# A change to a kernel

A Trainium2 kernel in raw Bass. Each change is traced through the code before it is run; then its result is given, and at the end why.

## The inputs

From the reference program:

~~~python
kernel_name = 'mk_gnn_preln_d1_gnn_r8_5bf8d1'
_drawn_inputs = setup_inputs
def setup_inputs(seed: int=0):
    np.random.seed(seed)
    _w = jnp.asarray
    def _rec_inputs():
        import jax
        import jax.numpy as jnp
        _gk = jax.random.key(seed)
        x = -0.000202 + 1 * jax.random.normal(jax.random.fold_in(_gk, 1), (12500, 128), jnp.float32)
        src = jax.random.randint(jax.random.fold_in(_gk, 2), (400000,), 0, 12500, jnp.int32)
        dst = jnp.minimum((12500 * jax.random.uniform(jax.random.fold_in(_gk, 3), (400000,)) ** 2.0).astype(jnp.int32), 99999)
        _o = jnp.argsort(dst, stable=True)
        src = src[_o]
        dst = dst[_o]
        edge_attr_64 = 0.000155561 + 1.00019 * jax.random.normal(jax.random.fold_in(_gk, 11), (400000, 64), jnp.float32)
        return (x, src, dst, edge_attr_64)
    x, src, dst, edge_attr_64 = _rec_inputs()
    def _L0_gnn_setup():
        import jax, jax.numpy as jnp
        import numpy as np
        N_NODES, N_EDGES = (6250, 75000)
        NODE_DIM, EDGE_DIM = (128, 64)
        H, HD = (4, 32)
        key = jax.random.key(seed)
        k = jax.random.split(key, 6)
        node_features = jax.random.normal(k[0], (N_NODES, NODE_DIM), jnp.float32)
        edge_indices = jax.random.randint(k[1], (2, N_EDGES), 0, N_NODES, jnp.int32)
        edge_features = jax.random.normal(k[2], (N_EDGES, EDGE_DIM), jnp.float32)
        W_node = jax.random.normal(k[3], (H * HD, NODE_DIM), jnp.float32) / np.sqrt(NODE_DIM).astype(np.float32)
        W_edge = jax.random.normal(k[4], (H * HD, EDGE_DIM), jnp.float32) / np.sqrt(EDGE_DIM).astype(np.float32)
        a = jax.random.normal(k[5], (H, 3 * HD), jnp.float32)
        return {'node_features': node_features, 'edge_indices': edge_indices, 'edge_features': edge_features, 'W_node': W_node, 'W_edge': W_edge, 'a': a}
    _L0_gnn_all = _L0_gnn_setup()
    _L0_gnn_in = {k: v for k, v in _L0_gnn_all.items() if k in ('W_node', 'W_edge', 'a')}
    del _L0_gnn_all
    return {'x': x, 'src': src, 'dst': dst, 'edge_attr_64': edge_attr_64, 'L0_gnn_W_node': _L0_gnn_in['W_node'], 'L0_gnn_W_edge': _L0_gnn_in['W_edge'], 'L0_gnn_a': _L0_gnn_in['a']}
def setup_inputs(seed=0):
    import zlib
    import numpy as np
    out = dict(_drawn_inputs(seed))
    spreads = {}
    factors = {}
    for name, (base, spread) in spreads.items():
        noise = np.random.default_rng([zlib.crc32(name.encode()), seed]).standard_normal(out[name].shape)
        drawn = base * np.exp(spread * noise) if base else spread * noise
        out[name] = jnp.asarray(drawn.astype(out[name].dtype))
    for name, factor in factors.items():
        out[name] = (out[name] * factor).astype(out[name].dtype)
    return out
~~~

## The kernel

This version passes the check below. Parts that the changes do not touch are left out, as marked.

~~~python
from contextlib import ExitStack
import concourse.bass as bass
from concourse import mybir
F32 = mybir.dt.float32
BF16 = mybir.dt.bfloat16
I32 = mybir.dt.int32
ALU = mybir.AluOpType
ACT = mybir.ActivationFunctionType
AX_X = mybir.AxisListType.X
P = 128
CHUNK = 25
SLOTS = CHUNK + 1
GROUP = 7
OUT_GROUP = 14
EPS = 1e-5
SLOPE = 0.2
ZERO_PARTS = 10
def gnn_kernel(nc, x, src, dst_runs, dst, heads, run_edges, feats, w_node, w_node_t, w_edge, a_cols, out):
    E, N, D = dst.shape[0] * dst.shape[1], out.shape[0], out.shape[1]
    H = 4
    HD = D // H
    FE = w_edge.shape[1]
    RUN = E // P
    T = RUN // CHUNK
    PAIRS = SLOTS // 2
    KT = N // P
    HW = HD + 1
    W = H * HW
    RW = W + H
    HEADS, HEAD = dst.shape
    QT = HEADS // P
    NG, NO = KT // GROUP, KT // OUT_GROUP
    assert HEADS == QT * P and RUN == T * CHUNK and T % 2 == 1 and N == KT * P and KT % (2 * GROUP) == 0
    table = nc.dram_tensor("table", (N, W), F32).ap()
    tgt_table = nc.dram_tensor("tgt_table", (N, H), F32).ap()
    first_edge = nc.dram_tensor("first_edge", (N, 1), I32).ap()
    seeds = nc.dram_tensor("seeds", (E + N, H), F32).ap()
    running = nc.dram_tensor("running", (E + P, RW), F32).ap()
# ... lines 39 to 41 left out
    seeds_v = seeds[0:E, :].rearrange("(p c) h -> p (c h)", p=P)
# ... lines 43 to 45 left out
    with ExitStack() as ctx:
        def sb(name, shape, dt=F32):
            return ctx.enter_context(nc.sbuf_tensor(name, shape, dt))
        def sem(name):
            return ctx.enter_context(nc.semaphore(name))
        wn = sb("wn", [P, D])
        we2 = sb("we2", [P, 2, FE])
        ac = sb("ac", [P, 3])
        ab = sb("ab", [P, 3, H])
        wc = sb("wc", [P, RW])
        wscore = sb("wscore", [P, 2, H])
        ident = sb("ident", [P, P])
        ones = sb("ones", [P, P])
        node_i = sb("node_i", [P, KT + 1], I32)
        node_id = sb("node_id", [P, KT + 1])
        group_i = sb("group_i", [P, GROUP, P], I32)
        group_id = sb("group_id", [P, GROUP, P])
# ... lines 63 to 70 left out
        half_id = sb("half_id", [P, KT])
# ... lines 72 to 91 left out
        re_i = sb("re_i", [P, 5], I32)
        re = sb("re", [P, 5])
        cont = sb("cont", [P, 1])
        tail_id = sb("tail_id", [P, 1])
        bt = sb("bt", [P, 4])
        rep = sb("rep", [P, 1])
        diag = sb("diag", [P, H, P])
        same = sb("same", [P, P])
        tail_next_i = sb("tail_next_i", [P, 1], I32)
# ... lines 101 to 127 left out
        zeros = terms[:, :, :, :].rearrange("p h w s -> p (h w s)")[:, 0:RUN * H // ZERO_PARTS]
        x_all = [rows[:, :, :, :].rearrange("p b c w -> p (b c w)")[:, 0:KT * D // 2],
                 fade_w[:, :, :, :, :].rearrange("p b h w s -> p (b h w s)")[:, 0:KT * D // 2]]
        def as_groups(buffer, width):
            return buffer[:, 0:2 * OUT_GROUP * width].rearrange("p (b k w) -> p b k w", b=2, k=OUT_GROUP)
# ... lines 133 to 138 left out
        run_spare_i = sb("run_spare_i", [P, 1], I32)
        run_spare = sb("run_spare", [P, 1])
# ... lines 141 to 147 left out
        banks = ctx.enter_context(nc.psum_tensor("banks", [P, 8, 512], F32))
        def pair(name):
            return [sem(f"{name}{b}") for b in range(2)]
        heads_in, weights_in, edges_in = sem("heads_in"), sem("weights_in"), sem("edges_in")
        zeros_set, seeds_zeroed = sem("zeros_set"), sem("seeds_zeroed")
        node_iota, ident_zero, ident_set, ones_set, ids_ready = sem("node_iota"), sem("ident_zero"), sem("ident_set"), sem("ones_set"), sem("ids_ready")
        cleared, spread_a, vectors, weights_ready = sem("cleared"), sem("spread_a"), sem("vectors"), sem("weights_ready")
        assert ZERO_PARTS < NG
        X_PARTS = [(0, 1), (1, KT // GROUP // 2)]
        x_part = [pair(f"x_part{n}_") for n in range(len(X_PARTS))]
        shifted, held = sem("shifted"), sem("held")
        located, pool_past, dve_past = sem("located"), sem("pool_past"), sem("dve_past")
        heads_moved, compared, pieces_summed, piece_ready, probe_in, probed = sem("heads_moved"), sem("compared"), sem("pieces_summed"), sem("piece_ready"), pair("probe_in"), sem("probed")
        x_stats, x_aggr, x_var, x_dev, x_rstd, x_normed = sem("x_stats"), sem("x_aggr"), sem("x_var"), sem("x_dev"), sem("x_rstd"), sem("x_normed")
        transposed, ht_ready, projected, tab_ready, table_out, tgt_kept = pair("transposed"), sem("ht_ready"), sem("projected"), sem("tab_ready"), pair("table_out"), sem("tgt_kept")
        tgt_out, node_step, nodes_placed, first_out = sem("tgt_out"), sem("node_step"), sem("nodes_placed"), sem("first_out")
        edge_step, tail_diag, tail_spread, same_ready, tail_ready, tail_end_in, tail_step = (
            sem("edge_step"), sem("tail_diag"), sem("tail_spread"), sem("same_ready"), sem("tail_ready"), sem("tail_end_in"), sem("tail_step"))
# ... lines 166 to 178 left out
            sem("last_staged"), pair("fin_in"), pair("xg_in"), sem("fin_step"), sem("fin_exp_in"), sem("fin_exp"), sem("fin_free"),
            sem("y_ready"), pair("y_out"))
        block = ctx.enter_context(nc.Block())
        def at_least(eng, s, value):
            if not (isinstance(value, int) and value <= 0):
                eng.wait_ge(s, value)
        def pairwise(eng, n, step, lagging=None, lag=1):
            def both(t, b, before):
                step(t, b, before)
                if lagging and not (isinstance(t, int) and t < lag):
                    if lag == 1:
                        lagging(t - 1, 1 - b, before if b else before - 1)
                    else:
                        lagging(t - 2, b, before - 1)
            peeled = 2 + n % 2
            for t in range(peeled):
                both(t, t % 2, t // 2)
            with eng.Fori(0, (n - peeled) // 2) as j:
                for i in range(2):
                    both(peeled + 2 * j + i, (peeled + i) % 2, (peeled + i) // 2 + j)
            if lagging:
                for t in range(n - lag, n):
                    lagging(t, t % 2, t // 2)
        assert NG % 2 == 0 and NO % 2 == 1
        @block.sync
        def _(sp):
            sp.dma_start(heads_i[:, :], heads).then_inc(heads_in, 16)
            sp.dma_start(wn[:, :], w_node).then_inc(weights_in, 16)
            sp.dma_start(wc[:, 0:W].rearrange("p (h w) -> p h w", h=H)[:, :, 0:HD],
                         w_node_t.rearrange("p (h w) -> p h w", h=H)).then_inc(weights_in, 16)
            for half in range(2):
                sp.dma_start(we2[:, half, :], w_edge).then_inc(weights_in, 16)
            sp.dma_start(ac[:, :], a_cols).then_inc(weights_in, 16)
            sp.dma_start(re_i[:, :], run_edges).then_inc(edges_in, 16)
            x_pairs = x_v.rearrange("p (a b n) -> p b a n", b=2, n=GROUP * D)
            x_to = [x_all[b].rearrange("p (a n) -> p a n", n=GROUP * D) for b in range(2)]
            for n, (i, j) in enumerate(X_PARTS):
                for b in range(2):
                    sp.dma_start(x_to[b][:, i:j, :], x_pairs[:, b, i:j, :]).then_inc(x_part[n][b], 16)
            def load_inputs(t, b):
                sp.dma_start(src_c[:, b, :], src[:, bass.ds(t * CHUNK, CHUNK)]).then_inc(src_in[b], 16)
                sp.dma_start(dst_c[:, b, :], dst_runs[:, bass.ds(t * CHUNK, SLOTS)]).then_inc(dstc_in[b], 16)
                sp.dma_start(feat_c[:, b, :, :].rearrange("p i e -> p (i e)"), feats[bass.ds(t * P, P), :]).then_inc(feat_in[b], 16)
            for b in range(2):
                load_inputs(b, b)
            sp.wait_ge(zeros_set, 1)
            with sp.Fori(0, ZERO_PARTS) as j:
                sp.wait_ge(piece_ready, j + (NG - ZERO_PARTS))
                sp.dma_start(seeds_v[:, bass.ds(j * (RUN * H // ZERO_PARTS), RUN * H // ZERO_PARTS)], zeros).then_inc(seeds_zeroed, 16)
            sp.wait_ge(tgt_kept, NG)
            sp.dma_start(tgt_table_v, tgt_all[:, :, :].rearrange("p k h -> p (k h)")).then_inc(tgt_out, 16)
            sp.wait_ge(located, 1)
            sp.dma_start(fe[0:P - 1, KT:KT + 1], fe[1:P, 0:1]).then_inc(shifted, 16)
            sp.wait_ge(nodes_placed, 1)
            sp.dma_start(first_edge_v, fe_i[:, :]).then_inc(first_out, 16)
            sp.wait_ge(run_seed_in, 16)
            for b in range(2):
                sp.wait_ge(seed_out[b], 16 * GROUP * NG // 2)
            sp.dma_start(seeds_v[:, 0:H], run_seed[:, :]).then_inc(seeds_ready, 16)
            sp.wait_ge(seeds_ready, 16)
            def store_running(t, b, before):
                sp.wait_ge(dump_ready, t + 1)
                sp.dma_start(running_v[:, bass.ds(t * (CHUNK * RW), CHUNK * RW)],
                             dump[:, b, :, :].rearrange("p c w -> p (c w)")).then_inc(dumped[b], 16)
            def load_chunk(t, b, before):
                at_least(sp, terms_ready, t - 1)
                if not isinstance(t, int) or t >= 2:
                    load_inputs(t, b)
                sp.dma_start(seed_c[:, b, :, :], seeds_v[:, bass.ds(t * (CHUNK * H), CHUNK * H)].rearrange("p (c h) -> p c h", h=H)).then_inc(seed_in[b], 16)
            pairwise(sp, T, load_chunk, store_running, lag=2)
            def load_x_again(g, b, before):
                at_least(sp, y_ready, g - 1)
                sp.dma_start(x_g[:, b, :, :], x_v[:, bass.ds(g * (OUT_GROUP * D), OUT_GROUP * D)].rearrange("p (k d) -> p k d", k=OUT_GROUP)).then_inc(xg_in[b], 16)
            def store_y(g, b, before):
                sp.wait_ge(y_ready, g + 1)
                sp.dma_start(out_v[:, bass.ds(g * (OUT_GROUP * D), OUT_GROUP * D)], y_g[:, b, :, :].rearrange("p k d -> p (k d)")).then_inc(y_out[b], 16)
            sp.wait_ge(terms_ready, T)
            pairwise(sp, NO, load_x_again, store_y, lag=2)
            sp.wait_ge(y_out[0], 16 * ((NO + 1) // 2))
            sp.wait_ge(y_out[1], 16 * (NO // 2))
        @block.gpsimd
        def _(pool):
            def gather(to, rows_of, idx):
                return pool.indirect_dma_start(to, None, rows_of, bass.IndirectOffsetOnAxis(ap=idx, axis=0))
            def scatter(rows_of, idx, values):
                return pool.indirect_dma_start(rows_of, bass.IndirectOffsetOnAxis(ap=idx, axis=0), values, None)
            pool.iota(node_i[:, :], pattern=[[1, KT + 1]], base=0, channel_multiplier=KT).then_inc(node_iota, 1)
            pool.iota(group_i[:, :, :], pattern=[[1, GROUP], [KT, P]], base=0, channel_multiplier=0).then_inc(node_iota, 1)
            pool.iota(run_spare_i[:, :], pattern=[[0, 1]], base=E, channel_multiplier=1).then_inc(node_iota, 1)
            pool.memset(ident[:, :], 0.0).then_inc(ident_zero, 1)
            pool.memset(ones[:, :], 1.0).then_inc(ones_set, 1)
            pool.wait_ge(ident_zero, 1)
            pool.affine_select(out=ident[:, :], in_=ident[:, :], compare_op=ALU.not_equal, fill=1.0, base=0,
                               pattern=[[-1, P]], channel_multiplier=1).then_inc(ident_set, 1)
            pool.memset(zeros, 0.0).then_inc(zeros_set, 1)
            def probe(s, b, before):
                at_least(pool, probed, GROUP * (s - 1))
                pool.wait_ge(piece_ready, s + 1)
                pool.sem_inc(pool_past, 1)
                for i in range(GROUP):
                    gather(probe_rows[b][:, i, :], dst, piece_i[:, b, i:i + 1]).then_inc(probe_in[b], 16)
            pairwise(pool, NG, probe)
            def place_seeds():
                pool.wait_ge(edges_in, 16)
                pool.wait_ge(tgt_out, 16)
                gather(run_seed[:, :], tgt_table, re_i[:, 0:1]).then_inc(run_seed_in, 16)
                pool.wait_ge(seeds_zeroed, 16 * ZERO_PARTS)
                def scatter_seeds(g, b, before):
                    pool.wait_ge(staged, 2 * g + 2)
                    pool.sem_inc(pool_past, 1)
                    for i in range(GROUP):
                        scatter(seeds, seed_idx[:, b, i:i + 1], seed_val[:, b, i, :]).then_inc(seed_out[b], 16)
                pairwise(pool, NG, scatter_seeds)
                pool.wait_ge(first_out, 16)
                pool.wait_ge(tail_ready, 1)
                gather(tail_end_i[:, :], first_edge, tail_next_i[:, :]).then_inc(tail_end_in, 16)
            for b in range(2):
                pool.wait_ge(table_out[b], 16 * NG // 2)
            def gather_chunk(t, b, before):
                pool.wait_ge(src_in[b], 16 * (before + 1))
                pool.sem_inc(pool_past, 1)
                for c in range(CHUNK):
                    gather(rows[:, b, c, :], table, src_c[:, b, c:c + 1]).then_inc(rows_in[b], 16)
            def gather_and_seed(t, b, before):
                gather_chunk(t, b, before)
                if isinstance(t, int) and t == 0:
                    place_seeds()
# ... lines 306 to 313 left out
            def gather_last(g, b, before):
                pool.wait_ge(last_staged, g + 1)
                at_least(pool, y_ready, g - 1)
                pool.sem_inc(pool_past, 1)
                for i in range(OUT_GROUP):
                    gather(fin_rows[:, b, i, :], running[0:E, :], last_idx[:, b, i:i + 1]).then_inc(fin_in[b], 16)
            pairwise(pool, NO, gather_last)
        @block.tensor
        def _(pe):
            pe.wait_ge(weights_in, 16 * 5)
            pe.wait_ge(spread_a, H)
            pe.matmul(banks[:, 7, 0:2 * H], wn[:, :], ab[:, 0:2, :].rearrange("p j h -> p (j h)"), start=True, stop=True).then_inc(vectors, 1)
            pe.matmul(banks[:, 7, 2 * H:3 * H], we2[:, :, :].rearrange("p a f -> p (a f)"), ab[:, 2, :], start=True, stop=True).then_inc(vectors, 1)
            pe.wait_ge(tail_diag, 1)
            pe.wait_ge(ones_set, 1)
            pe.matmul(banks[:, 6, 0:P], ones[:, :], diag[:, 0, :], start=True, stop=True).then_inc(tail_spread, 1)
            pe.wait_ge(ident_set, 1)
            pe.wait_ge(weights_ready, 3)
            pe.wait_ge(same_ready, 1)
            def sum_pieces(g, b, before):
                pe.wait_ge(compared, g + 1)
                at_least(pe, piece_ready, g)
                for i in range(GROUP):
                    for q in range(QT):
                        last = pe.matmul(banks[:, 7, i:i + 1], past[:, q, i, :], ones_b[:, :], start=(q == 0), stop=(q == QT - 1))
                last.then_inc(pieces_summed, 1)
            def project(g, b, before):
                pe.wait_ge(x_normed, g + 1)
                at_least(pe, ht_ready, 2 * g)
                for i in range(GROUP):
                    last = pe.transpose(banks[:, 2 * b + i // 4, (i % 4) * P:(i % 4 + 1) * P], xn[:, b, i, :], ident[:, :])
                last.then_inc(transposed[b], 1)
                pe.wait_ge(ht_ready, 2 * g + 2)
                at_least(pe, tab_ready, g)
                for i in range(GROUP):
                    last = pe.matmul(banks[:, 4 + i // 3, (i % 3) * RW:(i % 3 + 1) * RW], ht[:, i * P:(i + 1) * P], wc[:, :],
                                     start=True, stop=True)
                last.then_inc(projected, 1)
            pairwise(pe, NG, sum_pieces, project)
            pe.wait_ge(tab_ready, NG)
            def score_chunk(t, b, before):
                pe.wait_ge(feat_in[b], 16 * (before + 1))
                for i in range(PAIRS):
                    last = pe.matmul(banks[:, b, i * 2 * H:(i + 1) * 2 * H], feat_c[:, b, i, :],
                                     wscore[:, :, :].rearrange("p a h -> p (a h)"), start=True, stop=True)
                last.then_inc(scores_ready, 1)
            pairwise(pe, T, score_chunk)
            pe.wait_ge(gmax_diag, 1)
            pe.matmul(banks[:, 2, :], ones[:, :], diag[:, :, :].rearrange("p h q -> p (h q)"), start=True, stop=True).then_inc(gmax_spread, 1)
            pe.wait_ge(tail_scaled, 1)
            pe.matmul(banks[:, 3, 0:W], same[:, :], tail_s[:, :, :].rearrange("p h w -> p (h w)"), start=True, stop=True).then_inc(tail_sums, 1)
        @block.scalar
        def _(act):
            def count_piece(s, b, before):
                act.wait_ge(probe_in[b], 16 * GROUP * (before + 1))
                for i in range(GROUP):
                    at_least(act, probed, s * GROUP + i - 1)
                    act.activation(signs[:, (b + i) % 2, :], probe_rows[b][:, i, :], ACT.Sign, bias=half_id[:, bass.ds(s * GROUP + i, 1)], scale=-1.0,
                                   accum_out=below[:, bass.ds(s * GROUP + i, 1)]).then_inc(probed, 1)
            def deviation(g, b, before):
                act.wait_ge(x_var, g + 1)
                at_least(act, x_rstd, g - 1)
                act.activation(dev[:, b, :], var[:, :], ACT.Sqrt).then_inc(x_dev, 1)
            def relu(g, b, before):
                act.wait_ge(transposed[b], before + 1)
                at_least(act, projected, g)
                flat = banks[:, 2 * b:2 * b + 2, :].rearrange("p a n -> p (a n)")
                act.activation(ht[:, 0:4 * P], flat[:, 0:4 * P], ACT.Relu).then_inc(ht_ready, 1)
                act.activation(ht[:, 4 * P:GROUP * P], flat[:, 4 * P:GROUP * P], ACT.Relu).then_inc(ht_ready, 1)
            def take_rows(g, b, before):
                act.wait_ge(projected, g + 1)
                at_least(act, table_out[b], 16 * before)
                act.activation(tab[:, b, 0:GROUP - 1, :].rearrange("p (a i) w -> p a (i w)", i=3), banks[:, 4:6, 0:3 * RW], ACT.Copy)
                act.activation(tab[:, b, GROUP - 1, :], banks[:, 6, 0:RW], ACT.Copy).then_inc(tab_ready, 1)
                act.wait_ge(tab_ready, g + 1)
                act.activation(tgt_all[:, bass.ds(g * GROUP, GROUP), :], tab[:, b, :, W:RW], ACT.Copy).then_inc(tgt_kept, 1)
                act.dma_start(table_v[:, bass.ds(g * GROUP, GROUP), :], tab[:, b, :, 0:W]).then_inc(table_out[b], 16)
            def relu_and_count(g, b, before):
                relu(g, b, before)
                count_piece(g, b, before)
                take_rows(g, b, before)
            pairwise(act, NG, deviation, relu_and_count)
            act.wait_ge(nodes_placed, 3)
            act.wait_ge(tgt_kept, NG)
            def stage_seeds(g, b, before):
                at_least(act, seed_out[b], 16 * GROUP * before)
                act.activation(seed_idx[:, b, :], seed_at[:, bass.ds(g * GROUP, GROUP)], ACT.Copy).then_inc(staged, 1)
                act.activation(seed_val[:, b, :, :], tgt_all[:, bass.ds(g * GROUP, GROUP), :], ACT.Copy).then_inc(staged, 1)
            pairwise(act, NG, stage_seeds)
            def exps(t, b):
                act.wait_ge(expo_ready, t + 1)
                act.activation(expd[:, :, :, :], expo[:, :, :, :], ACT.Exp).then_inc(exps_ready, 1)
            def widen(t, b):
                act.wait_ge(fade_ready, t + 1)
                at_least(act, summed, t - 1)
                act.activation(fade_w[:, b, :, :, :], fade[:, b, :, None, :].to_broadcast([P, H, HW, SLOTS]), ACT.Copy).then_inc(fade_wide, 1)
            def carry(t, b):
                act.wait_ge(summed, t)
                act.activation(terms[:, :, :, 0], sums[:, 1 - b, :, :, CHUNK], ACT.Copy).then_inc(carried, 1)
            def empty(t, b, before):
                act.wait_ge(summed, t + 1)
                at_least(act, dumped[b], 16 * before)
                act.activation(dump[:, b, :, 0:W].rearrange("p c (h w) -> p h w c", h=H), sums[:, b, :, :, 1:SLOTS], ACT.Copy)
                act.activation(dump[:, b, :, W:RW].rearrange("p c h -> p h c"), top[:, b, :, 1:SLOTS], ACT.Copy).then_inc(dump_ready, 1)
            def weights(t, b, before):
                exps(t, b)
                widen(t, b)
                if not (isinstance(t, int) and t == 0):
                    carry(t, b)
# ... lines 423 to 425 left out
            def stage_last(g, b, before):
                at_least(act, fin_in[b], 16 * OUT_GROUP * before)
                act.activation(last_idx[:, b, :], last_at[:, bass.ds(g * OUT_GROUP, OUT_GROUP)], ACT.Copy).then_inc(last_staged, 1)
            def fin_exps(g, b, before):
                act.wait_ge(fin_exp_in, g + 1)
                act.activation(d1[:, :, :], fin_top[:, :, :], ACT.Exp, scale=-1.0).then_inc(fin_exp, 1)
            pairwise(act, NO, stage_last, fin_exps)
        @block.vector
        def _(dve):
            dve.wait_ge(heads_in, 16)
            dve.tensor_copy(head[:, 0, :], heads_i[:, :]).then_inc(ids_ready, 1)
            dve.memset(ones_b[:, :], 1.0)
            dve.wait_ge(node_iota, 3)
            dve.tensor_copy(group_id[:, :, :], group_i[:, :, :])
            dve.tensor_copy(run_spare[:, :], run_spare_i[:, :])
            dve.tensor_copy(node_id[:, :], node_i[:, :]).then_inc(ids_ready, 1)
            dve.tensor_scalar(half_id[:, :], node_i[:, 0:KT], -0.5, None, ALU.add)
            dve.memset(ab[:, :, :], 0.0).then_inc(cleared, 1)
            dve.memset(wscore[:, :, :], 0.0).then_inc(cleared, 1)
            dve.wait_ge(ids_ready, 2)
            def compare(s, b, before):
                at_least(dve, heads_moved, s)
                at_least(dve, pieces_summed, s)
                for q in range(QT):
                    last = dve.tensor_scalar(past[:, q, :, :], group_id[:, :, :], head[:, b, q:q + 1], None, ALU.is_gt)
                last.then_inc(compared, 1)
                dve.tensor_scalar(head[:, 1 - b, :], head[:, b, :], -float(GROUP), None, ALU.add).then_inc(heads_moved, 1)
            def find_piece(s, b, before):
                dve.wait_ge(pieces_summed, s + 1)
                at = bass.ds(s * GROUP, GROUP)
                dve.tensor_scalar(piece[:, at], banks[:, 7, 0:GROUP], -1.0, 0.0, ALU.add, ALU.max)
                at_least(dve, probe_in[b], 16 * GROUP * before)
                dve.tensor_scalar(piece_i[:, b, :], banks[:, 7, 0:GROUP], -1.0, 0.0, ALU.add, ALU.max).then_inc(piece_ready, 1)
            dve.wait_ge(cleared, 2)
            dve.wait_ge(weights_in, 16 * 5)
            for h in range(H):
                dve.tensor_copy(ab[HD * h:HD * (h + 1), :, h], ac[HD * h:HD * (h + 1), :]).then_inc(spread_a, 1)
            dve.wait_ge(vectors, 2)
            dve.tensor_copy(wc[:, 0:W].rearrange("p (h w) -> p h w", h=H)[:, :, HD], banks[:, 7, 0:H])
            dve.tensor_copy(wc[:, W:RW], banks[:, 7, H:2 * H]).then_inc(weights_ready, 1)
            for half in range(2):
                dve.tensor_copy(wscore[FE * half:FE * (half + 1), half, :], banks[FE * half:FE * (half + 1), 7, 2 * H:3 * H]).then_inc(weights_ready, 1)
            step = 0
            def link(s, ins):
                nonlocal step
                step += 1
                ins.then_inc(s, 1)
                dve.wait_ge(s, step)
            dve.wait_ge(edges_in, 16)
            link(edge_step, dve.tensor_copy(re[:, :], re_i[:, :]))
            link(edge_step, dve.tensor_tensor(cont[:, :], re[:, 1:2], re[:, 2:3], ALU.is_equal))
            link(edge_step, dve.scalar_tensor_tensor(tail_id[:, :], re[:, 1:2], 1.0, cont[:, :], ALU.add, ALU.mult))
            link(edge_step, dve.tensor_scalar(tail_id[:, :], tail_id[:, :], -1.0, None, ALU.add))
            link(edge_step, dve.tensor_tensor(bt[:, 0:1], re[:, 3:4], re[:, 1:2], ALU.is_equal))
            link(edge_step, dve.tensor_tensor(bt[:, 1:2], re[:, 3:4], re[:, 4:5], ALU.is_equal))
            link(edge_step, dve.tensor_tensor(bt[:, 2:3], bt[:, 0:1], bt[:, 1:2], ALU.mult))
            link(edge_step, dve.tensor_scalar(bt[:, 3:4], bt[:, 2:3], -1.0, 1.0, ALU.mult, ALU.add))
            link(edge_step, dve.tensor_tensor(rep[:, :], bt[:, 3:4], cont[:, :], ALU.mult))
            dve.tensor_scalar(tail_next_i[:, :], re[:, 1:2], 1.0, None, ALU.add).then_inc(tail_ready, 1)
            dve.wait_ge(ident_set, 1)
            dve.tensor_scalar(diag[:, 0, :], ident[:, :], tail_id[:, 0:1], None, ALU.mult).then_inc(tail_diag, 1)
            dve.wait_ge(tail_spread, 1)
            dve.tensor_scalar(same[:, :], banks[:, 6, 0:P], tail_id[:, 0:1], None, ALU.is_equal).then_inc(same_ready, 1)
            def moments(g, b, before):
                for n, (i, j) in enumerate(X_PARTS):
                    if isinstance(g, int) and i == g // 2 or not isinstance(g, int) and i > 0:
                        dve.wait_ge(x_part[n][b], 16)
                at_least(dve, x_normed, g - 1)
                for i in range(GROUP):
                    last = dve.bn_stats(st[:, i, :], x_all[b][:, bass.ds(before * (GROUP * D) + i * D, D)])
                last.then_inc(x_stats, 1)
                dve.wait_ge(x_stats, g + 1)
                dve.sem_inc(dve_past, 1)
                for i in range(GROUP):
                    last = dve.bn_aggr(mv[:, b, i, :], st[:, i, :])
                last.then_inc(x_aggr, 1)
                at_least(dve, x_dev, g)
                dve.wait_ge(x_aggr, g + 1)
                dve.tensor_scalar(var[:, :], mv[:, b, :, 1], EPS, None, ALU.add).then_inc(x_var, 1)
            def normalize(g, b, before):
                dve.wait_ge(x_dev, g + 1)
                at_least(dve, x_normed, g)
                dve.reciprocal(rstd[:, :], dev[:, b, :]).then_inc(x_rstd, 1)
                dve.wait_ge(x_rstd, g + 1)
                at_least(dve, transposed[b], before)
                for i in range(GROUP):
                    last = dve.tensor_scalar(xn[:, b, i, :], x_all[b][:, bass.ds(before * (GROUP * D) + i * D, D)], mv[:, b, i, 0:1], rstd[:, i:i + 1], ALU.subtract, ALU.mult)
                last.then_inc(x_normed, 1)
            def find_and_measure(t, b, before):
                compare(t, b, before)
                moments(t, b, before)
                if not (isinstance(t, int) and t == 0):
                    normalize(t - 1, 1 - b, before if b else before - 1)
                find_piece(t, b, before)
            pairwise(dve, NG, find_and_measure)
            normalize(NG - 1, 1, NG // 2 - 1)
            step = 0
            link(node_step, dve.memset(fe[:, KT:KT + 1], float(E)))
            dve.wait_ge(probed, KT)
            link(node_step, dve.tensor_scalar(below[:, :], below[:, :], 0.5, HEAD / 2, ALU.mult, ALU.add))
            dve.scalar_tensor_tensor(fe[:, 0:KT], piece[:, :], float(HEAD), below[:, :], ALU.mult, ALU.add).then_inc(located, 1)
            dve.wait_ge(shifted, 16)
            link(node_step, dve.tensor_tensor(deg[:, :], fe[:, 1:KT + 1], fe[:, 0:KT], ALU.subtract))
            link(node_step, dve.tensor_scalar(some[:, :], deg[:, :], 0.0, None, ALU.is_gt))
# ... lines 530 to 533 left out
            dve.tensor_copy(fe_i[:, :], fe[:, 0:KT]).then_inc(nodes_placed, 1)
            dve.tensor_tensor(seed_at[:, :], seed_at[:, :], spare[:, :], ALU.add).then_inc(nodes_placed, 1)
            dve.tensor_scalar(last_at[:, :], fe[:, 1:KT + 1], -1.0, 0.0, ALU.add, ALU.max).then_inc(nodes_placed, 1)
            dve.memset(keep[:, :, 0], 0.0)
            for b in range(2):
                dve.memset(fade[:, b, :, 0], 0.0)
                dve.memset(top[:, b, :, :], 0.0)
            dve.memset(tgt_s[:, :, CHUNK], 0.0)
            dve.wait_ge(seeds_zeroed, 16 * ZERO_PARTS)
            dve.memset(terms[:, :, :, 0], 0.0).then_inc(carries, 1)
            dve.wait_ge(carries, 1)
            def scan(dst_ap, factors, plus, combine):
                return dve.tensor_tensor_scan(dst_ap, factors, plus, 0.0, ALU.mult, combine)
            def flat(ap):
                return ap.rearrange("p h s -> p (h s)")
            def flat4(ap):
                return ap.rearrange("p h w s -> p (h w s)")
            def chunk(t, b, before):
                at_least(dve, summed, t)
                dve.wait_ge(dstc_in[b], 16 * (before + 1))
                dve.tensor_tensor(keep[:, :, 1:SLOTS], dst_c[:, b, None, 1:SLOTS].to_broadcast([P, H, CHUNK]),
                                  dst_c[:, b, None, 0:CHUNK].to_broadcast([P, H, CHUNK]), ALU.is_equal).then_inc(kept, 1)
                dve.wait_ge(seed_in[b], 16 * (before + 1))
                dve.tensor_copy(seed_s[:, :, 0], tgt_s[:, :, CHUNK])
                dve.tensor_copy(seed_s[:, :, 1:SLOTS], seed_c[:, b, :, :].rearrange("p c h -> p h c")).then_inc(seeded, 1)
                dve.wait_ge(seeded, t + 1)
                dve.wait_ge(kept, t + 1)
                scan(flat(tgt_s[:, :, :]), flat(keep[:, :, :]), flat(seed_s[:, :, :]), ALU.add).then_inc(tgt_filled, 1)
                dve.wait_ge(tgt_filled, t + 1)
                dve.wait_ge(scores_ready, t + 1)
                dve.tensor_tensor(att[:, :, :], banks[:, b, 0:CHUNK * H].rearrange("p (c h) -> p h c", h=H), tgt_s[:, :, 1:SLOTS], ALU.add).then_inc(added, 1)
                dve.wait_ge(added, t + 1)
                dve.wait_ge(rows_in[b], 16 * CHUNK * (before + 1))
                rows_h = rows[:, b, :, :].rearrange("p c (h w) -> p h w c", h=H)
                dve.tensor_tensor(att[:, :, :], att[:, :, :], rows_h[:, :, HD, :], ALU.add).then_inc(scored, 1)
                dve.wait_ge(scored, t + 1)
                dve.scalar_tensor_tensor(att[:, :, :], att[:, :, :], SLOPE, att[:, :, :], ALU.mult, ALU.max).then_inc(leaked, 1)
                dve.wait_ge(leaked, t + 1)
                dve.tensor_copy(att_s[:, :, 0], top[:, 1 - b, :, CHUNK])
                dve.tensor_scalar(att_s[:, :, 1:SLOTS], att[:, :, :], 0.0, None, ALU.max).then_inc(floored, 1)
                dve.wait_ge(floored, t + 1)
                at_least(dve, dump_ready, t - 1)
                scan(flat(top[:, b, :, :]), flat(keep[:, :, :]), flat(att_s[:, :, :]), ALU.max).then_inc(topped, 1)
                dve.wait_ge(topped, t + 1)
                dve.tensor_tensor(expo[:, 0, :, :], keep[:, :, 1:SLOTS], top[:, b, :, 0:CHUNK], ALU.mult).then_inc(faded, 1)
                dve.tensor_tensor(expo[:, 1, :, :], att[:, :, :], top[:, b, :, 1:SLOTS], ALU.subtract)
                dve.wait_ge(faded, t + 1)
                dve.tensor_tensor(expo[:, 0, :, :], expo[:, 0, :, :], top[:, b, :, 1:SLOTS], ALU.subtract).then_inc(expo_ready, 1)
                dve.memset(rows_h[:, :, HD, :], 1.0)
                dve.wait_ge(exps_ready, t + 1)
                dve.scalar_tensor_tensor(expd[:, 0, :, :], expo[:, 0, :, :], 0.0, expd[:, 0, :, :], ALU.is_ge, ALU.max).then_inc(held, 1)
                dve.wait_ge(held, t + 1)
                dve.scalar_tensor_tensor(fade[:, b, :, 1:SLOTS], expd[:, 0, :, :], 1.0, keep[:, :, 1:SLOTS], ALU.min, ALU.mult).then_inc(fade_ready, 1)
                at_least(dve, summed, t)
                dve.wait_ge(fade_ready, t + 1)
                dve.tensor_tensor(terms[:, :, :, 1:SLOTS], rows_h, expd[:, 1, :, None, :].to_broadcast([P, H, HW, CHUNK]), ALU.mult).then_inc(terms_ready, 1)
                dve.wait_ge(terms_ready, t + 1)
                dve.wait_ge(fade_wide, t + 1)
# ... lines 592 to 638 left out
def kernel(**inputs):
# ... lines 640 to 678 left out
    args = {n: nc.dram_tensor(f"in_{n}", v.shape, mybir.dt.from_np(v.dtype), kind="ExternalInput").ap() for n, v in arrays.items()}
    out = nc.dram_tensor("out", (padded, d), F32, kind="ExternalOutput").ap()
# ... lines 681 to 684 left out
~~~

## The check

Each version is built for the chip and then run in the instruction-level simulator with its race detector on. The run must end, and the outputs must be finite and agree with the reference within bounds. A version can fail by a data race, a semaphore race, a deadlock, NaN or inf, wrong values, a read of memory that it has not written, or a refusal by the build. The simulator fills memory that was never written with NaN and refuses most reads of bytes that still belong to an earlier tile.

## Change 1, to the kernel above

~~~diff
--- before.py
+++ after.py
@@ -152,10 +152,9 @@
         zeros_set, seeds_zeroed = sem("zeros_set"), sem("seeds_zeroed")
         node_iota, ident_zero, ident_set, ones_set, ids_ready = sem("node_iota"), sem("ident_zero"), sem("ident_set"), sem("ones_set"), sem("ids_ready")
         cleared, spread_a, vectors, weights_ready = sem("cleared"), sem("spread_a"), sem("vectors"), sem("weights_ready")
-        assert ZERO_PARTS < NG
-        X_PARTS = [(0, 1), (1, KT // GROUP // 2)]
-        x_part = [pair(f"x_part{n}_") for n in range(len(X_PARTS))]
-        shifted, held = sem("shifted"), sem("held")
+        assert ZERO_PARTS == 2 * (NG // 2 - 2)
+        x_first, x_next = pair("x_first"), pair("x_next")
+        shifted, held, halved = sem("shifted"), sem("held"), sem("halved")
         located, pool_past, dve_past = sem("located"), sem("pool_past"), sem("dve_past")
         heads_moved, compared, pieces_summed, piece_ready, probe_in, probed = sem("heads_moved"), sem("compared"), sem("pieces_summed"), sem("piece_ready"), pair("probe_in"), sem("probed")
         x_stats, x_aggr, x_var, x_dev, x_rstd, x_normed = sem("x_stats"), sem("x_aggr"), sem("x_var"), sem("x_dev"), sem("x_rstd"), sem("x_normed")
@@ -182,7 +181,7 @@
         def at_least(eng, s, value):
             if not (isinstance(value, int) and value <= 0):
                 eng.wait_ge(s, value)
-        def pairwise(eng, n, step, lagging=None, lag=1):
+        def pairwise(eng, n, step, lagging=None, lag=1, more=0):
             def both(t, b, before):
                 step(t, b, before)
                 if lagging and not (isinstance(t, int) and t < lag):
@@ -190,7 +189,7 @@
                         lagging(t - 1, 1 - b, before if b else before - 1)
                     else:
                         lagging(t - 2, b, before - 1)
-            peeled = 2 + n % 2
+            peeled = 2 + n % 2 + more
             for t in range(peeled):
                 both(t, t % 2, t // 2)
             with eng.Fori(0, (n - peeled) // 2) as j:
@@ -212,19 +211,25 @@
             sp.dma_start(re_i[:, :], run_edges).then_inc(edges_in, 16)
             x_pairs = x_v.rearrange("p (a b n) -> p b a n", b=2, n=GROUP * D)
             x_to = [x_all[b].rearrange("p (a n) -> p a n", n=GROUP * D) for b in range(2)]
-            for n, (i, j) in enumerate(X_PARTS):
+            def load_x(a, arrived):
                 for b in range(2):
-                    sp.dma_start(x_to[b][:, i:j, :], x_pairs[:, b, i:j, :]).then_inc(x_part[n][b], 16)
+                    sp.dma_start(x_to[b][:, bass.ds(a, 1), :], x_pairs[:, b, bass.ds(a, 1), :]).then_inc(arrived[b], 16)
+            load_x(0, x_first)
+            load_x(1, x_next)
+            sp.wait_ge(zeros_set, 1)
+            with sp.Fori(0, NG // 2 - 2) as j:
+                for b in range(2):
+                    sp.wait_ge(x_next[b], 16 * (j + 1))
+                sp.wait_ge(x_stats, 2 * j + 2)
+                load_x(j + 2, x_next)
+                for half in range(2):
+                    sp.dma_start(seeds_v[:, bass.ds((2 * j + half) * (RUN * H // ZERO_PARTS), RUN * H // ZERO_PARTS)], zeros).then_inc(seeds_zeroed, 16)
             def load_inputs(t, b):
                 sp.dma_start(src_c[:, b, :], src[:, bass.ds(t * CHUNK, CHUNK)]).then_inc(src_in[b], 16)
                 sp.dma_start(dst_c[:, b, :], dst_runs[:, bass.ds(t * CHUNK, SLOTS)]).then_inc(dstc_in[b], 16)
                 sp.dma_start(feat_c[:, b, :, :].rearrange("p i e -> p (i e)"), feats[bass.ds(t * P, P), :]).then_inc(feat_in[b], 16)
             for b in range(2):
                 load_inputs(b, b)
-            sp.wait_ge(zeros_set, 1)
-            with sp.Fori(0, ZERO_PARTS) as j:
-                sp.wait_ge(piece_ready, j + (NG - ZERO_PARTS))
-                sp.dma_start(seeds_v[:, bass.ds(j * (RUN * H // ZERO_PARTS), RUN * H // ZERO_PARTS)], zeros).then_inc(seeds_zeroed, 16)
             sp.wait_ge(tgt_kept, NG)
             sp.dma_start(tgt_table_v, tgt_all[:, :, :].rearrange("p k h -> p (k h)")).then_inc(tgt_out, 16)
             sp.wait_ge(located, 1)
@@ -320,16 +325,6 @@
             pairwise(pool, NO, gather_last)
         @block.tensor
         def _(pe):
-            pe.wait_ge(weights_in, 16 * 5)
-            pe.wait_ge(spread_a, H)
-            pe.matmul(banks[:, 7, 0:2 * H], wn[:, :], ab[:, 0:2, :].rearrange("p j h -> p (j h)"), start=True, stop=True).then_inc(vectors, 1)
-            pe.matmul(banks[:, 7, 2 * H:3 * H], we2[:, :, :].rearrange("p a f -> p (a f)"), ab[:, 2, :], start=True, stop=True).then_inc(vectors, 1)
-            pe.wait_ge(tail_diag, 1)
-            pe.wait_ge(ones_set, 1)
-            pe.matmul(banks[:, 6, 0:P], ones[:, :], diag[:, 0, :], start=True, stop=True).then_inc(tail_spread, 1)
-            pe.wait_ge(ident_set, 1)
-            pe.wait_ge(weights_ready, 3)
-            pe.wait_ge(same_ready, 1)
             def sum_pieces(g, b, before):
                 pe.wait_ge(compared, g + 1)
                 at_least(pe, piece_ready, g)
@@ -349,7 +344,21 @@
                     last = pe.matmul(banks[:, 4 + i // 3, (i % 3) * RW:(i % 3 + 1) * RW], ht[:, i * P:(i + 1) * P], wc[:, :],
                                      start=True, stop=True)
                 last.then_inc(projected, 1)
-            pairwise(pe, NG, sum_pieces, project)
+            def sum_and_prepare(g, b, before):
+                sum_pieces(g, b, before)
+                if isinstance(g, int) and g == 0:
+                    pe.wait_ge(weights_in, 16 * 5)
+                    pe.wait_ge(spread_a, H)
+                    pe.matmul(banks[:, 5, 0:2 * H], wn[:, :], ab[:, 0:2, :].rearrange("p j h -> p (j h)"), start=True, stop=True).then_inc(vectors, 1)
+                    pe.matmul(banks[:, 5, 2 * H:3 * H], we2[:, :, :].rearrange("p a f -> p (a f)"), ab[:, 2, :], start=True, stop=True).then_inc(vectors, 1)
+                if isinstance(g, int) and g == 1:
+                    pe.wait_ge(tail_diag, 1)
+                    pe.wait_ge(ones_set, 1)
+                    pe.matmul(banks[:, 6, 0:P], ones[:, :], diag[:, 0, :], start=True, stop=True).then_inc(tail_spread, 1)
+                    pe.wait_ge(ident_set, 1)
+                    pe.wait_ge(weights_ready, 3)
+                    pe.wait_ge(same_ready, 1)
+            pairwise(pe, NG, sum_and_prepare, project)
             pe.wait_ge(tab_ready, NG)
             def score_chunk(t, b, before):
                 pe.wait_ge(feat_in[b], 16 * (before + 1))
@@ -390,9 +399,17 @@
                 act.dma_start(table_v[:, bass.ds(g * GROUP, GROUP), :], tab[:, b, :, 0:W]).then_inc(table_out[b], 16)
             def relu_and_count(g, b, before):
                 relu(g, b, before)
-                count_piece(g, b, before)
-                take_rows(g, b, before)
-            pairwise(act, NG, deviation, relu_and_count)
+                if isinstance(g, int) and g == 0:
+                    act.wait_ge(halved, 1)
+                    take_rows(g, b, before)
+                elif isinstance(g, int) and g == NG - 1:
+                    take_rows(g, b, before)
+                    count_piece(g - 1, 1 - b, before)
+                    count_piece(g, b, before)
+                else:
+                    count_piece(g - 1, 1 - b, before if b else before - 1)
+                    take_rows(g, b, before)
+            pairwise(act, NG, deviation, relu_and_count, more=2)
             act.wait_ge(nodes_placed, 3)
             act.wait_ge(tgt_kept, NG)
             def stage_seeds(g, b, before):
@@ -436,12 +453,7 @@
             dve.tensor_copy(head[:, 0, :], heads_i[:, :]).then_inc(ids_ready, 1)
             dve.memset(ones_b[:, :], 1.0)
             dve.wait_ge(node_iota, 3)
-            dve.tensor_copy(group_id[:, :, :], group_i[:, :, :])
-            dve.tensor_copy(run_spare[:, :], run_spare_i[:, :])
-            dve.tensor_copy(node_id[:, :], node_i[:, :]).then_inc(ids_ready, 1)
-            dve.tensor_scalar(half_id[:, :], node_i[:, 0:KT], -0.5, None, ALU.add)
-            dve.memset(ab[:, :, :], 0.0).then_inc(cleared, 1)
-            dve.memset(wscore[:, :, :], 0.0).then_inc(cleared, 1)
+            dve.tensor_copy(group_id[:, :, :], group_i[:, :, :]).then_inc(ids_ready, 1)
             dve.wait_ge(ids_ready, 2)
             def compare(s, b, before):
                 at_least(dve, heads_moved, s)
@@ -456,40 +468,53 @@
                 dve.tensor_scalar(piece[:, at], banks[:, 7, 0:GROUP], -1.0, 0.0, ALU.add, ALU.max)
                 at_least(dve, probe_in[b], 16 * GROUP * before)
                 dve.tensor_scalar(piece_i[:, b, :], banks[:, 7, 0:GROUP], -1.0, 0.0, ALU.add, ALU.max).then_inc(piece_ready, 1)
-            dve.wait_ge(cleared, 2)
-            dve.wait_ge(weights_in, 16 * 5)
-            for h in range(H):
-                dve.tensor_copy(ab[HD * h:HD * (h + 1), :, h], ac[HD * h:HD * (h + 1), :]).then_inc(spread_a, 1)
-            dve.wait_ge(vectors, 2)
-            dve.tensor_copy(wc[:, 0:W].rearrange("p (h w) -> p h w", h=H)[:, :, HD], banks[:, 7, 0:H])
-            dve.tensor_copy(wc[:, W:RW], banks[:, 7, H:2 * H]).then_inc(weights_ready, 1)
-            for half in range(2):
-                dve.tensor_copy(wscore[FE * half:FE * (half + 1), half, :], banks[FE * half:FE * (half + 1), 7, 2 * H:3 * H]).then_inc(weights_ready, 1)
             step = 0
+            def start_links():
+                nonlocal step
+                step = 0
             def link(s, ins):
                 nonlocal step
                 step += 1
                 ins.then_inc(s, 1)
                 dve.wait_ge(s, step)
-            dve.wait_ge(edges_in, 16)
-            link(edge_step, dve.tensor_copy(re[:, :], re_i[:, :]))
-            link(edge_step, dve.tensor_tensor(cont[:, :], re[:, 1:2], re[:, 2:3], ALU.is_equal))
-            link(edge_step, dve.scalar_tensor_tensor(tail_id[:, :], re[:, 1:2], 1.0, cont[:, :], ALU.add, ALU.mult))
-            link(edge_step, dve.tensor_scalar(tail_id[:, :], tail_id[:, :], -1.0, None, ALU.add))
-            link(edge_step, dve.tensor_tensor(bt[:, 0:1], re[:, 3:4], re[:, 1:2], ALU.is_equal))
-            link(edge_step, dve.tensor_tensor(bt[:, 1:2], re[:, 3:4], re[:, 4:5], ALU.is_equal))
-            link(edge_step, dve.tensor_tensor(bt[:, 2:3], bt[:, 0:1], bt[:, 1:2], ALU.mult))
-            link(edge_step, dve.tensor_scalar(bt[:, 3:4], bt[:, 2:3], -1.0, 1.0, ALU.mult, ALU.add))
-            link(edge_step, dve.tensor_tensor(rep[:, :], bt[:, 3:4], cont[:, :], ALU.mult))
-            dve.tensor_scalar(tail_next_i[:, :], re[:, 1:2], 1.0, None, ALU.add).then_inc(tail_ready, 1)
-            dve.wait_ge(ident_set, 1)
-            dve.tensor_scalar(diag[:, 0, :], ident[:, :], tail_id[:, 0:1], None, ALU.mult).then_inc(tail_diag, 1)
-            dve.wait_ge(tail_spread, 1)
-            dve.tensor_scalar(same[:, :], banks[:, 6, 0:P], tail_id[:, 0:1], None, ALU.is_equal).then_inc(same_ready, 1)
+            def spread_weights():
+                dve.memset(ab[:, :, :], 0.0).then_inc(cleared, 1)
+                dve.memset(wscore[:, :, :], 0.0).then_inc(cleared, 1)
+                dve.wait_ge(cleared, 2)
+                dve.wait_ge(weights_in, 16 * 5)
+                for h in range(H):
+                    dve.tensor_copy(ab[HD * h:HD * (h + 1), :, h], ac[HD * h:HD * (h + 1), :]).then_inc(spread_a, 1)
+            def place_weights():
+                dve.wait_ge(vectors, 2)
+                dve.tensor_copy(wc[:, 0:W].rearrange("p (h w) -> p h w", h=H)[:, :, HD], banks[:, 7, 0:H])
+                dve.tensor_copy(wc[:, W:RW], banks[:, 7, H:2 * H]).then_inc(weights_ready, 1)
+                for half in range(2):
+                    dve.tensor_copy(wscore[FE * half:FE * (half + 1), half, :], banks[FE * half:FE * (half + 1), 7, 2 * H:3 * H]).then_inc(weights_ready, 1)
+            def find_boundaries():
+                dve.tensor_copy(run_spare[:, :], run_spare_i[:, :])
+                dve.tensor_copy(node_id[:, :], node_i[:, :])
+                dve.tensor_scalar(half_id[:, :], node_i[:, 0:KT], -0.5, None, ALU.add).then_inc(halved, 1)
+                start_links()
+                dve.wait_ge(edges_in, 16)
+                link(edge_step, dve.tensor_copy(re[:, :], re_i[:, :]))
+                link(edge_step, dve.tensor_tensor(cont[:, :], re[:, 1:2], re[:, 2:3], ALU.is_equal))
+                link(edge_step, dve.scalar_tensor_tensor(tail_id[:, :], re[:, 1:2], 1.0, cont[:, :], ALU.add, ALU.mult))
+                link(edge_step, dve.tensor_scalar(tail_id[:, :], tail_id[:, :], -1.0, None, ALU.add))
+                link(edge_step, dve.tensor_tensor(bt[:, 0:1], re[:, 3:4], re[:, 1:2], ALU.is_equal))
+                link(edge_step, dve.tensor_tensor(bt[:, 1:2], re[:, 3:4], re[:, 4:5], ALU.is_equal))
+                link(edge_step, dve.tensor_tensor(bt[:, 2:3], bt[:, 0:1], bt[:, 1:2], ALU.mult))
+                link(edge_step, dve.tensor_scalar(bt[:, 3:4], bt[:, 2:3], -1.0, 1.0, ALU.mult, ALU.add))
+                link(edge_step, dve.tensor_tensor(rep[:, :], bt[:, 3:4], cont[:, :], ALU.mult))
+                dve.tensor_scalar(tail_next_i[:, :], re[:, 1:2], 1.0, None, ALU.add).then_inc(tail_ready, 1)
+                dve.wait_ge(ident_set, 1)
+                dve.tensor_scalar(diag[:, 0, :], ident[:, :], tail_id[:, 0:1], None, ALU.mult).then_inc(tail_diag, 1)
+                dve.wait_ge(tail_spread, 1)
+                dve.tensor_scalar(same[:, :], banks[:, 6, 0:P], tail_id[:, 0:1], None, ALU.is_equal).then_inc(same_ready, 1)
             def moments(g, b, before):
-                for n, (i, j) in enumerate(X_PARTS):
-                    if isinstance(g, int) and i == g // 2 or not isinstance(g, int) and i > 0:
-                        dve.wait_ge(x_part[n][b], 16)
+                if isinstance(g, int):
+                    dve.wait_ge(x_first[b], 16)
+                else:
+                    dve.wait_ge(x_next[b], 16 * before)
                 at_least(dve, x_normed, g - 1)
                 for i in range(GROUP):
                     last = dve.bn_stats(st[:, i, :], x_all[b][:, bass.ds(before * (GROUP * D) + i * D, D)])
@@ -513,10 +538,19 @@
                 last.then_inc(x_normed, 1)
             def find_and_measure(t, b, before):
                 compare(t, b, before)
+                if isinstance(t, int) and t == 0:
+                    spread_weights()
+                    find_piece(t, b, before)
+                    return
+                if isinstance(t, int) and t == 1:
+                    place_weights()
+                    find_piece(t, b, before)
+                    find_boundaries()
+                    moments(0, 0, 0)
                 moments(t, b, before)
-                if not (isinstance(t, int) and t == 0):
-                    normalize(t - 1, 1 - b, before if b else before - 1)
-                find_piece(t, b, before)
+                normalize(t - 1, 1 - b, before if b else before - 1)
+                if not isinstance(t, int):
+                    find_piece(t, b, before)
             pairwise(dve, NG, find_and_measure)
             normalize(NG - 1, 1, NG // 2 - 1)
             step = 0
~~~

### Trace

1. The hunks in diff order.
   - Semaphores: the assert becomes `ZERO_PARTS == 2 * (NG // 2 - 2)`; `x_part` becomes `x_first`, `x_next`; `halved` is new.
   - `pairwise`: `more` enlarges the peel.
   - sync: x is loaded one group pair at a time by `load_x`, with the seed zeroing in the same loop.
   - tensor, first hunk: the weight and tail preamble is removed, with its waits on `weights_in`, `spread_a`, `tail_diag`, `ones_set`, `ident_set`, `weights_ready`, `same_ready`.
   - tensor, second hunk: the preamble returns inside `sum_and_prepare`; the two vector matmuls now write bank 5, and the tail matmul still writes bank 6.
   - scalar: `count_piece` lags one group further; `more=2`.
   - vector: setup is split into `spread_weights`, `place_weights`, `find_boundaries`; `moments` waits on `x_first`/`x_next`; `find_and_measure` orders them.

2. Sizes. There are 12500 nodes, and KT must be a multiple of 14. KT=98 gives N=12544, NG=14, NO=7. That satisfies `NO % 2 == 1`, and the new assert reads 10 == 2*(7-2) = 10. H=4, D=128, HD=32, W=132, RW=136, GROUP=7.

3. Loading of x. `load_x(0, x_first)` fills part 0 and `load_x(1, x_next)` part 1. The Fori runs j=0..4. At j=0 it waits `x_next[b]` 16 and `x_stats` 2, then loads part 2; at j=4 it waits 80 and `x_stats` 10, then loads part 6. All seven parts arrive.
   Can a count be met by mixed increments? Each next load on a semaphore is issued only after the previous 16 has fully arrived, so `16 * before` names parts 1..before exactly. In `moments`, g=0 and g=1 wait `x_first[b]`; from t=2, before=1 waits 16, and at t=12, before=6 waits 96, reached after j=4. This closes, and it respects the Trainium skill's DMA page warning about two in-flight DMAs sharing one semaphore.

4. Seed zeroing. The slices are 2j+half = 0..9, ten increments of 16, which is the 160 that `16 * ZERO_PARTS` expects. The source `zeros` is guarded by `zeros_set`, and the later write to `terms` still waits `seeds_zeroed` 160. Closed.

5. Scalar order. With `more=2` the peel is t=0..3, and the lagging calls there are g=0,1,2 as integers. g=0 waits `halved` and takes rows; g=1 counts piece 0 with b=0, before=0; g=2 counts piece 1 with b=1, before=0. In the loop, t=4 lags to g=3 and counts piece 2 with b=0, before=1. The final call, g=13, takes rows and counts 12 and 13. That is 14 pieces, hence `probed` 98 = KT.
   Does the delay close a cycle? `find_piece(4)` waits `probe_in[0]` 112, which is probe(0)'s; probe(2) needs `probed` 7, from count 0 after relu(1), which needs `x_normed` 2, made by the vector engine at t=2 ahead of `find_piece(2)`. Progress exists.

6. Early vector and tensor order. The vector engine at t=0 runs `compare(0)`, `spread_weights`, `find_piece(0)`. The tensor engine at g=0 runs `sum_pieces(0)` and then, after `spread_a` 4, the two vector matmuls.
   At t=1 the vector engine runs `compare(1)`, `place_weights`, `find_piece(1)`, `find_boundaries`, `moments(0)`, `moments(1)`, `normalize(0)`. The tensor engine's `sum_pieces(1)` waits `compared` 2 and `piece_ready` 1, both supplied before; then `tail_diag` from `find_boundaries`. `same_ready` comes after `tail_spread`. No cycle shows here, and `half_id` precedes `halved`.

7. Who writes the bytes that `place_weights` reads? The writes are `pe.matmul(banks[:, 5, 0:2 * H], ...)` and `pe.matmul(banks[:, 5, 2 * H:3 * H], ...)`, each incrementing `vectors`. The reads after `dve.wait_ge(vectors, 2)` are `banks[:, 7, 0:H]`, `banks[:, 7, H:2 * H]` and `banks[FE * half:..., 7, 2 * H:3 * H]`. The writer moved to bank 5 and the reader stayed on bank 7; no printed line reads the vectors from bank 5.
   Bank 7 by then holds only what `sum_pieces(0)` wrote: columns 0..6. Column 7 and columns 8..11 have no printed writer. So the first copy reads columns 0..3, which are piece counts; the second reads 4..7, with column 7 unwritten; the `wscore` copies read 8..11, unwritten.

8. Is that read at least ordered against the next user of bank 7? `sum_pieces(1)` waits `compared` 2 and `piece_ready` 1. The vector engine raises `compared` to 2 in `compare(1)`, before `place_weights`; `piece_ready` 1 came from `find_piece(0)`. So matmuls into `banks[:, 7, i:i + 1]` for i=0..6 may start while the vector engine is still updating `head` and then copying columns 0..3 of bank 7. The wait on `vectors` covers only tensor work from g=0, ahead of `sum_pieces(1)`; `pieces_summed` 2 is first waited for in `find_piece(1)`, after the copies.
   Nothing orders the writes and reads in either direction. The Trainium skill's PSUM page states that a TensorE write and a VectorE read on one bank and quadrant at once raise a collision, disjoint columns included. Here columns 0..3 are even the same bytes.

9. Timing of that pair. `vectors` 2 depends on `spread_a`, given at t=0 and followed by `find_piece(0)` and all of `compare(1)`, so it is likely already met when `place_weights` waits. The tensor engine is then parked at `compared` 2 and starts its 7*QT matmuls as the vector engine does one small `head` update and reaches the first copy. The overlap is close to direct, and the missing order holds on every schedule.

10. Remaining places. Bank 5 is next written by `project(0)`, on the same engine, after `weights_ready` 3; bank 6 as `tail_spread` is read before `same_ready`, ahead of project. `node_id` and `run_spare` are written by the vector engine in `find_boundaries`, well before `nodes_placed`; their readers are partly left out.

11. Weighing. The bank mismatch produces three faults: an unordered tensor write against the first copy of bank 7, then a read of column 7 that nothing wrote, then wrong `wc` and `wscore`. The first copy touches only written columns, and its conflict with `sum_pieces(1)` stands ahead of the unwritten read in program order. The forecast is a data race on PSUM bank 7, with an unwritten read as the runner-up.

Verdict before the run: it fails with a data race (chance of passing: 2 in 100).

### Result

The version read memory that it had not written, or went out of bounds.

~~~text
RuntimeError: Attempt to read data for psum tensor banks (id: 1) accessed memory that's partially uninitialized
~~~

## Trying a fix

Step 7 found this fault: the message's partially uninitialized read of psum tensor `banks` fits `banks[:, 7, H:2 * H]`, whose column 7 has no writer. The repair must make all three `place_weights` reads follow the vector matmuls into bank 5, leaving bank 7 to the piece counts.

~~~diff
--- before.py
+++ after.py
@@ -487,8 +487,8 @@
             def place_weights():
                 dve.wait_ge(vectors, 2)
-                dve.tensor_copy(wc[:, 0:W].rearrange("p (h w) -> p h w", h=H)[:, :, HD], banks[:, 7, 0:H])
-                dve.tensor_copy(wc[:, W:RW], banks[:, 7, H:2 * H]).then_inc(weights_ready, 1)
+                dve.tensor_copy(wc[:, 0:W].rearrange("p (h w) -> p h w", h=H)[:, :, HD], banks[:, 5, 0:H])
+                dve.tensor_copy(wc[:, W:RW], banks[:, 5, H:2 * H]).then_inc(weights_ready, 1)
                 for half in range(2):
-                    dve.tensor_copy(wscore[FE * half:FE * (half + 1), half, :], banks[FE * half:FE * (half + 1), 7, 2 * H:3 * H]).then_inc(weights_ready, 1)
+                    dve.tensor_copy(wscore[FE * half:FE * (half + 1), half, :], banks[FE * half:FE * (half + 1), 5, 2 * H:3 * H]).then_inc(weights_ready, 1)
             def find_boundaries():
                 dve.tensor_copy(run_spare[:, :], run_spare_i[:, :])
~~~

Both matmuls fill columns 0..11 of bank 5 before `vectors` reaches 2, and `project(0)` rewrites that bank only after `weights_ready` 3, so the reads are written and ordered. `sum_pieces(1)` stays in bank 7 and no longer meets the copies. No count or space changes. The remaining risk is a fault in the reordered setup or the one-group count delay that the early stop hid; steps 3 to 6 find their counts closing, so passing is likely. Chance of passing: 87 in 100.

The patched version passed the check.

The passing run confirms that reading the vectors from bank 5 cures the fault, and shows no second fault behind it; the patched version was not run on a chip. It adds no wait and gives up no part of the change. Whether the unordered meeting with `sum_pieces(1)` would have been reported was not tested alone. The printed lines show no other reader left on the old bank.

## Why change 1 failed

The deciding rule comes from the check: PSUM that was never written may as a rule not be read. Before the change both vector matmuls wrote bank 7, so the three copies found their columns there. The tensor engine also waited for `weights_ready` 3 before its first `sum_pieces`, so no piece count could reach the bank while the copies read it.

On a chip the results would be wrong too (not run): `wc` and `wscore` would hold piece counts and leftover data, and the Trainium skill's PSUM page says a kernel starts with whatever the previous kernel on that core left there.

The trace in hindsight. Step 7 found the real cause and its exact columns; step 11 misranked it. It put the race first because "The first copy touches only written columns, and its conflict with `sum_pieces(1)` stands ahead of the unwritten read in program order." That assumed the conflict would be caught on the first copy. Step 9's "The overlap is close to direct" was a timing guess: in this run the read of column 7 was reported first, and no printed line writes that column. The missing order in step 8 is real in the code, but no run shows it reported; the patched version reads bank 5, so does not have it.

Step 5 also misnumbered a wait: `find_piece(4)` has before=2 and waits `probe_in[0]` 224, which needs probe(2) as well as probe(0); 112 is the wait of `find_piece(2)`. Its conclusion stands, since the chain it gives for probe(2) makes progress.

To carry over. When a change moves a matmul's output to another PSUM bank, match every reader's bank and columns to a writer.
